# Attention keys and the row-selector matrix padded from 120 to 128 columns for the transposed score products

A Trainium2 kernel in raw Bass, reviewed for correctness before it was run.

## The reference

~~~python
import numpy as np
import jax
import jax.numpy as jnp
def _softmax(x, axis=-1):
    return jax.nn.softmax(x, axis=axis)
def _gelu(x):
    return jax.nn.gelu(x, approximate=True)
def _silu(x):
    return jax.nn.silu(x)
def _sigmoid(x):
    return jax.nn.sigmoid(x)
def _layernorm(x, axis=-1, eps=1e-05):
    m = jnp.mean(x, axis=axis, keepdims=True)
    v = jnp.var(x, axis=axis, keepdims=True)
    return (x - m) / jnp.sqrt(v + eps)
def _scatter_add(tgt, idx, src, axis=0):
    return tgt.at[idx].add(src)
def _segment_sum(src, seg, n):
    return jax.ops.segment_sum(src, seg, n)
kernel_name = 'mk_flamingo_gated_d1_seqx_r4_757078'
def setup_inputs(seed: int=0):
    np.random.seed(seed)
    _w = jnp.asarray
    def _rec_inputs():
        import jax
        import jax.numpy as jnp
        _rk = jax.random.key(seed)
        x = 7.22e-05 + 1 * jax.random.normal(jax.random.fold_in(_rk, 1), (8, 256, 256), jnp.float32)
        _lenS = 256 - jax.random.randint(jax.random.fold_in(_rk, 7), (8,), 0, max(1, 256 // 4) + 1, jnp.int32)
        _lenS2 = 120 - jax.random.randint(jax.random.fold_in(_rk, 8), (8,), 0, max(1, 120 // 4) + 1, jnp.int32)
        _ctx_1024P = jax.random.normal(jax.random.fold_in(_rk, 11), (8, 16, 256), jnp.float32)
        _ctx_1024c = jax.random.dirichlet(jax.random.fold_in(_rk, 511), 0.3 * jnp.ones((16,), jnp.float32), (8, 120))
        _ctx_1024t = jnp.einsum('bsk,bkd->bsd', _ctx_1024c, _ctx_1024P)
        _ctx_1024t = _ctx_1024t * jax.lax.rsqrt(jnp.mean(jnp.square(_ctx_1024t)) + 1e-12) * 0.953939
        ctx_1024 = 4.13588e-05 + 0.999923 * (_ctx_1024t + 0.3 * jax.random.normal(jax.random.fold_in(_rk, 611), (8, 120, 256), jnp.float32))
        _g = jax.random.normal(jax.random.fold_in(_rk, 9001), (2, 1), jnp.float32)
        _g = jnp.sign(_g) * jnp.maximum(jnp.abs(_g), 1.0) + (_g == 0) * 1.0
        g_xattn = _g[0]
        g_ffn = _g[1]
        return (x, ctx_1024, g_xattn, g_ffn)
    x, ctx_1024, g_xattn, g_ffn = _rec_inputs()
    def _L0_xattn_setup():
        import jax, jax.numpy as jnp
        import numpy as np
        HEADS = 16
        DIM_HEAD = 64
        DIM = 256
        CTX_DIM = 256
        INNER = HEADS * DIM_HEAD
        key = jax.random.key(seed)
        ks = jax.random.split(key, 6)
        b, n, m = (4, 512, 512)
        x = jax.random.normal(ks[0], (b, n, DIM), dtype=jnp.float32)
        context = jax.random.normal(ks[1], (b, m, CTX_DIM), dtype=jnp.float32)
        s = 0.02
        w_q = jax.random.normal(ks[2], (DIM, INNER), dtype=jnp.float32) * s
        w_kv = jax.random.normal(ks[3], (CTX_DIM, 2 * INNER), dtype=jnp.float32) * s
        w_out = jax.random.normal(ks[4], (INNER, DIM), dtype=jnp.float32) * s
        b_out = jnp.zeros((DIM,), dtype=jnp.float32)
        return {'x': x, 'context': context, 'w_q': w_q, 'w_kv': w_kv, 'w_out': w_out, 'b_out': b_out}
    _L0_xattn_all = _L0_xattn_setup()
    _L0_xattn_in = {k: v for k, v in _L0_xattn_all.items() if k in ('w_q', 'w_kv', 'w_out', 'b_out')}
    del _L0_xattn_all
    def _L0_ffn_setup():
        import jax, jax.numpy as jnp
        import numpy as np
        B, T, D = (2, 512, 256)
        E, DFF, TOPK = (8, 1024, 2)
        TEMPERATURE = 1.0
        key = jax.random.key(seed)
        k_x, k_w1, k_w2, k_r = jax.random.split(key, 4)
        x = jax.random.normal(k_x, (B, T, D), dtype=jnp.float32)
        W1 = jax.random.normal(k_w1, (E, DFF, D), dtype=jnp.float32) * 0.02
        W2 = jax.random.normal(k_w2, (E, D, DFF), dtype=jnp.float32) * 0.02
        Wr = jax.random.normal(k_r, (E, D), dtype=jnp.float32) * 0.02
        return {'x': x, 'W1': W1, 'W2': W2, 'Wr': Wr}
    _L0_ffn_all = _L0_ffn_setup()
    _L0_ffn_in = {k: v for k, v in _L0_ffn_all.items() if k in ('W1', 'W2', 'Wr')}
    del _L0_ffn_all
    return {'x': x, 'ctx_1024': ctx_1024, 'g_xattn': g_xattn, 'g_ffn': g_ffn, 'L0_xattn_w_q': _L0_xattn_in['w_q'], 'L0_xattn_w_kv': _L0_xattn_in['w_kv'], 'L0_xattn_w_out': _L0_xattn_in['w_out'], 'L0_xattn_b_out': _L0_xattn_in['b_out'], 'L0_ffn_W1': _L0_ffn_in['W1'], 'L0_ffn_W2': _L0_ffn_in['W2'], 'L0_ffn_Wr': _L0_ffn_in['Wr']}
def reference(x, ctx_1024, g_xattn, g_ffn, L0_xattn_w_q, L0_xattn_w_kv, L0_xattn_w_out, L0_xattn_b_out, L0_ffn_W1, L0_ffn_W2, L0_ffn_Wr):
    import jax
    import jax.numpy as jnp
    def _L0_xattn_ref(x, context, w_q, w_kv, w_out, b_out):
        import jax, jax.numpy as jnp
        import numpy as np
        HEADS = 16
        DIM_HEAD = 64
        DIM = 256
        CTX_DIM = 256
        INNER = HEADS * DIM_HEAD
        b, n, _ = x.shape
        m = context.shape[1]
        scale = DIM_HEAD ** (-0.5)
        q = (x @ w_q).reshape(b, n, HEADS, DIM_HEAD)
        kv = (context @ w_kv).reshape(b, m, 2, HEADS, DIM_HEAD)
        k, v = (kv[:, :, 0], kv[:, :, 1])
        attn = jnp.einsum('bnhd,bmhd->bhnm', q, k) * scale
        attn = jax.nn.softmax(attn, axis=-1)
        out = jnp.einsum('bhnm,bmhd->bnhd', attn, v).reshape(b, n, INNER)
        return out @ w_out + b_out
    def _L0_ffn_ref(x, W1, W2, Wr):
        import jax, jax.numpy as jnp
        import numpy as np
        B, T, D = (2, 512, 256)
        E, DFF, TOPK = (8, 1024, 2)
        TEMPERATURE = 1.0
        logits = jnp.einsum('btd,ed->bte', x, Wr)
        probs = jax.nn.softmax(logits / TEMPERATURE, axis=-1)
        topk_vals, topk_idx = jax.lax.top_k(probs, TOPK)
        router_weights = topk_vals / topk_vals.sum(-1, keepdims=True)
        one_hot = jax.nn.one_hot(topk_idx, E, dtype=x.dtype)
        gate = jnp.einsum('btk,btke->bte', router_weights, one_hot)
        h = jax.nn.silu(jnp.einsum('btd,efd->btef', x, W1))
        y = jnp.einsum('btef,edf->bted', h, W2)
        out = jnp.einsum('bte,bted->btd', gate, y)
        return out
    x = x + jnp.tanh(g_xattn[0]) * _L0_xattn_ref(_layernorm(x, axis=-1), ctx_1024, L0_xattn_w_q, L0_xattn_w_kv, L0_xattn_w_out, L0_xattn_b_out)
    x = x + jnp.tanh(g_ffn[0]) * _L0_ffn_ref(_layernorm(x, axis=-1), L0_ffn_W1, L0_ffn_W2, L0_ffn_Wr)
    return x
_drawn_inputs = setup_inputs
def setup_inputs(seed=0):
    import zlib
    import numpy as np
    out = dict(_drawn_inputs(seed))
    spreads = {'L0_xattn_b_out': (0.0, 0.1)}
    factors = {'L0_xattn_w_q': 8.0}
    for name, (base, spread) in spreads.items():
        noise = np.random.default_rng([zlib.crc32(name.encode()), seed]).standard_normal(out[name].shape)
        drawn = base * np.exp(spread * noise) if base else spread * noise
        out[name] = jnp.asarray(drawn.astype(out[name].dtype))
    for name, factor in factors.items():
        out[name] = (out[name] * factor).astype(out[name].dtype)
    return out
~~~

## The kernel before

This version passed the check below.

Parts that the change does not touch are left out, as marked.

~~~python
from contextlib import ExitStack
import numpy as np
import concourse.bass as bass
from concourse import mybir
ALU = mybir.AluOpType
ACT = mybir.ActivationFunctionType
AX = mybir.AxisListType
F32 = mybir.dt.float32
F16 = mybir.dt.float16
BF16 = mybir.dt.bfloat16
I32 = mybir.dt.int32
U32 = mybir.dt.uint32
P = 128
B, N, D = 8, 256, 256
M = 120
HEADS, DH = 16, 64
INNER = HEADS * DH
E, DFF = 8, 1024
T = B * N
B_TOKENS = N
KC = D // P
NT = N // P
TT = T // P
PAIRS = HEADS // 2
HP = PAIRS // 2
UNITS = 4
IC = INNER // P
FC = DFF // P
TOPK = 2
TILES = TOPK * T // P + E - 1
BLOCKS = T // P
ENTRY = 16
XG = 4
EARLY_B = 5
EARLY = (TOPK * EARLY_B * B_TOKENS - E * (P - 1) + P - 1) // P
LISTED = 10
EPS = 1e-5
UP_W = 2.0 ** 14
UP_X = 2.0 ** 10
DOWN_Q = 2.0 ** -18
DOWN_KV = 2.0 ** -23
UP_H = 2.0 ** 6
LN_UP_P = float(np.log(4096.0))
EXPONENT = 0x7F800000
HALF_EXPONENT = float(127 << 22)
UP_W_OVER = float((2 * 127 + 14) << 23)
RSQRT_MAGIC = float(0x5F3759DF)
RSQRT_MAGIC_HALF = float(0x5F3759DF - (1 << 22) - (1 << 30))
PRODUCT_ORDER = (("Awq", 4), ("Q3", 2), ("X2T", -1), ("Q1", 2), ("LG", -1), ("FE", -2), ("Ka", 2), ("Vb", 1), ("OT0a", 0),
# ... lines 50 to 52 left out
FULL_ORDER = (("Awq", 4), ("Q3", 2), ("X2T", -1), ("Q1", 2), ("LG", -1), ("FE", -2), ("Ka", 2), ("Vb", 1), ("OT0a", 0),
# ... lines 54 to 56 left out
HIGH_ORDER = (("Q3", 1), ("Q1", 1), ("Ka", 1), ("Vb", 0), ("OT0a", -1), ("OT1b", -1), ("OT0b", -1), ("Kb", 1),
              ("Q2", 1), ("XT", 2), ("OT1a", 0), ("Va", 1), ("Q0", 2),)
FREE_ORDER = (("OT0b", -1), ("RK", -2), ("Q2", 1), ("PJ1", -1), ("XT", 2), ("PJ0", -1), ("Awk", 2), ("MT0", 1),
# ... lines 60 to 62 left out
JOB_BANKS = 3
WEIGHT_PARTS = 4
RESTS = ((NT, 4), (NT + 4, TT - NT - 4))
SUMS = (1, 3,)
IDENT, CONSTS = 5, 8
BOUNDS = ("Actx", "Awk", "Awq", "A3")
FOUND = ("FE", "FL")
ONCE = {**{name: 0 for name in BOUNDS}, "FE": EARLY_B - 1, "FL": B - 1}
PIECES = (((M, B * M),), ((0, INNER // 2), (INNER // 2, INNER)), ((0, INNER // 2), (INNER // 2, INNER)),
# ... lines 72 to 101 left out
JOBS = Jobs()
def run_tiles(eng, step):
    for t in range(LISTED, TILES - 1):
        step(t, t % 2, (t + 1) % XG, (t + 1) // XG, False)
    step(TILES - 1, (TILES - 1) % 2, None, None, True)
class Chain:
    def __init__(self, eng, sem):
# ... lines 109 to 113 left out
def build(nc, x, ctxT, wq, wkv, wo, bo, gx, gf, w1, w2, wr, out, xn2_dram, table, w1_dram):
    ctx = ExitStack()
    with ctx:
        def sem(name):
            return ctx.enter_context(nc.semaphore(name))
        def sb(name, shape, dt, scope=ctx):
            return scope.enter_context(nc.sbuf_tensor(name, shape, dt))
        w2s = sb("w2s", [P, E, 2, FC, D], F16)
        stage = [sb(f"stage{i}", [P, 2048], F32) for i in range(2)]
        ident = sb("ident", [P, P], F32)
        upper = sb("upper", [P, P], F16)
        ones = sb("ones", [P, P], F16)
        iota8 = sb("iota8", [P, E], F32)
        token = sb("token", [P, TT], F32)
# ... lines 128 to 136 left out
        row_id = sb("row_id", [P, 1], F32)
        tile_id = sb("tile_id", [P, TILES + 1], F32)
        base = [sb(f"base{i}", [P, E], F32) for i in range(2)]
        onesb = sb("onesb", [P, P], BF16)
        diag = sb("diag", [P, 2, P + 1], BF16)
        amc = sb("amc", [P, 2 * E], F32)
        pw12 = sb("pw12", [P, 2, E], F32)
        upw = [sb(f"upw{i}", [P, 2], F32) for i in range(2)]
        small8 = sb("small8", [P, 12, E], F32)
        small8i = sb("small8i", [P, 2, E], I32)
        blk = [sb(f"blk{i}", [P, 1], I32) for i in range(2)]
        expert_of = sb("expert_of", [P, TILES], I32)
        z_scale = sb("z_scale", [P, TILES], F32)
        h_scale = sb("h_scale", [P, TILES], F32)
        y_scale = sb("y_scale", [P, TILES], F32)
        row_of = sb("row_of", [P, TILES], I32)
        gate_y = sb("gate_y", [P, TILES], F32)
        expert_f = sb("expert_f", [P, TILES], F32)
        found = sb("found", [P, ENTRY * P], F32)
        by_expert = sb("by_expert", [P, TILES - EARLY, E], F32)
        one_hot = sb("one_hot", [P, TILES - EARLY, E], F32)
        att = ctx.enter_context(ExitStack())
        qT, kT = [None] * 2, [None] * 2
        def heads(i):
            qT[i] = sb(f"qT{i}", [P, 2, PAIRS, N], F16, att)
            kT[i] = sb(f"kT{i}", [P, 2, PAIRS, M], F16, att)
        w1_hi = sb("w1_hi", [P, KC * DFF], F16, att)
        wkvs = sb("wkvs", [P, 2, KC, 2 * INNER], F16, att)
        ctxs = sb("ctxs", [P, 2, KC, B * M], F16, att)
        ln_a = sb("ln_a", [P, 4, TT], F32, att)
        mv = sb("mv", [P, TT, 2], F32, att)
        ln_scale = sb("ln_scale", [P, TT], F32, att)
        ln_shift = sb("ln_shift", [P, TT], F32, att)
        wqs = sb("wqs", [P, 2, KC, INNER], F16, att)
        heads(0)
        v = [sb("v0", [M, 2, HEADS, DH + 1], F16, att), None]
        stats = sb("stats", [P, TT, 6], F32, att)
        xin = sb("xin", [P, NT, D], F32, att)
        xnT = sb("xnT", [P, 2, KC, N], F16, att)
        heads(1)
        v[1] = sb("v1", [M, 2, HEADS, DH + 1], F16, att)
        pT = [sb(f"pT{i}", [M, 2, 2, 2 * N], F16, att) for i in range(2)]
        sel = sb("sel", [P, HP, M], BF16, att)
        mT = sb("mT", [P, 2, N], BF16, att)
        nmp = [sb(f"nmp{i}", [P, NT, P], BF16, att) for i in range(2)]
        identb = sb("identb", [P, P], BF16, att)
        pT32 = sb("pT32", [M, 2, 2 * N], F32, att)
        wos = sb("wos", [P, 2, IC, D], F16, att)
        wrs = sb("wrs", [P, KC, E], F32, att)
        bout = sb("bout", [P, D], F32, att)
        xres = [sb(f"xres{i}", [P, D], F32, att) for i in range(NT)]
        o = [sb(f"o{i}", [P, INNER], F32, att) for i in range(NT)]
        oT = [sb(f"oT{i}", [P, 2, IC, P], F16, att) for i in range(NT)]
        x2 = [sb(f"x2_{i}", [P, D], F32, att) for i in range(NT)]
        xn2 = [sb(f"xn2_{i}", [P, D], F32, att) for i in range(NT)]
        xn2T = sb("xn2T", [P, NT, KC, P], F32, att)
        rsum = [sb(f"rsum{i}", [P, 4], F32, att) for i in range(NT)]
        stats2 = sb("stats2", [P, NT, 6], F32, att)
        mv2 = sb("mv2", [P, NT, 2], F32, att)
        ln_b = sb("ln_b", [P, 4, NT], F32, att)
        minus_half = sb("minus_half", [P, TT], F32, att)
        top = sb("top", [P, NT, 8], F32, att)
        chosen = sb("chosen", [P, NT, TOPK, E], F32, att)
        mask = sb("mask", [P, NT, E], F16, att)
        slot_e = sb("slot_e", [P, NT, E], F32, att)
        slot_m = chosen
        slot = [sb(f"slot{i}", [P, NT, TOPK], I32, att) for i in range(2)]
        ratio = sb("ratio", [P, 2, NT], F32, att)
        entry = [sb(f"entry{i}", [P, NT, TOPK, ENTRY], F32, att) for i in range(2)]
        att.close()
        xsT = [sb(f"xsT{i}", [P, 2, KC, P], F16) for i in range(2)]
        yt = [sb(f"yt{i}", [P, D], F32) for i in range(XG)]
        w1_tile = [sb(f"w1_tile{i}", [P, 2, KC, DFF], F16) for i in range(XG)]
        hT = [sb(f"hT{i}", [P, 2, FC, P], F16) for i in range(2)]
        hf = [sb(f"hf{i}", [P, DFF], F32) for i in range(2)]
        xg = [sb(f"xg{i}", [P, D], F32) for i in range(XG)]
        raw = w2s[:].rearrange("p e s c d -> p (e s c d)").bitcast(F32)
# ... lines 214 to 221 left out
        def pb(name):
            return ctx.enter_context(nc.psum_tensor(name, [P, 512], F32))
        max_pair = ctx.enter_context(nc.psum_tensor("max_pair", [P, 2, 512], F32))
        max_bank = [max_pair[:, i, :] for i in range(2)]
        st_bank = [pb(f"st_bank{i}") for i in range(2)]
        o_bank = pb("o_bank")
        j_bank = [pb(f"j_bank{i}") for i in range(JOB_BANKS)]
        s_bank, z_bank, y_bank = max_bank, st_bank, o_bank
        ident_done = sem("ident_done")
        const_done = sem("const_done")
# ... lines 232 to 242 left out
        xres_in = [sem(f"xres_in{i}") for i in range(NT)]
        zero_done = sem("zero_done")
        scales_done = sem("scales_done")
        ctx32_done = sem("ctx32_done")
# ... lines 247 to 307 left out
        def w2_part(e, part, c, n=512):
            return w2s[:, e, part].rearrange("p c d -> p (c d)")[:, c:c + n]
        w1_lo = stage[0][:].bitcast(F16).rearrange("p (k c) -> p k c", c=1024)[:, :, 0:512]
        RAWS = (raw_ctx, raw_k, raw_q, raw_v, raw_o)
        def half(i, part, lo, hi):
# ... lines 313 to 316 left out
        def _(sp):
            loaded = {(0, 0), (1, 0)}
            def first_time(what, n):
                if (what, n) in loaded:
                    return False
                loaded.add((what, n))
                return True
            def load_x(b):
                if not 0 < b < B or not first_time("x", b):
# ... lines 326 to 429 left out
        def _(pool):
# ... lines 431 to 434 left out
            pool.memset(diag[:, :, P:P + 1], 1e-30).then_inc(ident_done, 1)
            pool.iota(seg[:], [[T, E]], base=0, channel_multiplier=0,
                      allow_small_or_imprecise_dtypes=True).then_inc(ident_done, 1)
            pool.wait_ge(pool_chain, 1)
            chain.n = 1
            pool.affine_select(out=ident[:], in_=ident[:], compare_op=ALU.not_equal, fill=1.0, base=0,
                               pattern=[[-1, P]], channel_multiplier=1).then_inc(ident_done, 1)
            def norm_factors(b, part):
                if b:
# ... lines 444 to 461 left out
            def constants(b):
                if b:
                    return
                pool.memset(upper[:], 1.0).then_inc(pool_chain, 1)
                pool.memset(ones[:], 1.0).then_inc(const_done, 1)
                pool.iota(iota8[:], [[1, E]], base=0, channel_multiplier=0,
                          allow_small_or_imprecise_dtypes=True).then_inc(const_done, 1)
                pool.iota(token[:], [[P, TT]], base=0, channel_multiplier=1,
                          allow_small_or_imprecise_dtypes=True).then_inc(const_done, 1)
                pool.iota(row_id[:], [[0, 1]], base=0, channel_multiplier=1,
                          allow_small_or_imprecise_dtypes=True).then_inc(const_done, 1)
                pool.iota(tile_id[:], [[1, TILES + 1]], base=0, channel_multiplier=0,
                          allow_small_or_imprecise_dtypes=True).then_inc(const_done, 1)
                pool.memset(pad, 0.0).then_inc(pool_chain, 1)
                pool.memset(sel[:], 0.0).then_inc(pool_chain, 1)
                chain.n += 3
                pool.wait_ge(pool_chain, chain.n)
                for h in range(2):
                    ins = pool.iota(pad[64 * h:64 * h + 64, :, 0], [[1, 64]], base=T + 64 * h, channel_multiplier=0,
                                    allow_small_or_imprecise_dtypes=True)
                    if h == 0:
                        chain.link(ins)
                ins.then_inc(const_done, 1)
                pool.wait_ge(const_done, CONSTS - 2)
                pool.affine_select(out=upper[:], in_=upper[:], compare_op=ALU.is_gt, fill=0.0, base=0,
                                   pattern=[[1, P]], channel_multiplier=-1).then_inc(const_done, 1)
                for row in (0, 4, 64, 68):
                    ins = pool.affine_select(out=sel[:], in_=sel[:], compare_op=ALU.not_equal, fill=1.0, base=-row,
                                             pattern=[[-1, HP], [0, M]], channel_multiplier=1)
                    if row < 68:
                        chain.link(ins)
                ins.then_inc(const_done, 1)
                pool.wait_ge(const_done, CONSTS)
            def p_low(b, u, h):
                if not 0 <= b < B:
                    return
                g = UNITS * b + u
                pool.wait_ge(exp_done[h], g + 1)
                pool.tensor_tensor(pT[g % 2][:, 1, h, :], pT32[:, h, :], pT[g % 2][:, 0, h, :],
                                   ALU.subtract).then_inc(pT_low[h], 1)
            def residual(b, t):
                if not 0 <= b < B:
                    return
                pool.wait_ge(xres_in[t], 16 * (b + 1))
                if b == 0:
                    pool.wait_ge(tanh_done, 2)
                pool.tensor_tensor(xres[t][:], xres[t][:], bout[:], ALU.add).then_inc(xb_done[t], 1)
            def scatter(b, t):
                if not 0 <= b < B:
                    return
                if t == 0:
                    pool.wait_ge(route_done, b + 1)
                    if b == 0:
                        pool.wait_ge(table_in, 96)
# ... lines 516 to 656 left out
        def _(act):
# ... lines 658 to 667 left out
                    nc.scalar.activation(amax[:, 0:1], logit_scale[:], ACT.Silu)
            def weight_high(b, i, j):
                if b:
                    return
                lo, hi = PIECES[i][j]
                act.wait_ge(up_done[min(i, 3)], 1 if i < 3 else i - 2)
                nc.scalar.activation(half(i, 0, lo, hi), RAWS[i][:, :, lo:hi], ACT.Copy,
                                     scale=up[:, i:i + 1]).then_inc(w_high[i][j], 1)
            def bank_full(name, b):
                act.wait_ge(job_full, JOBS.fulled(name, b))
                return j_bank[JOBS.bank(name, b)]
            def x_high(b):
                if not 0 < b < B:
                    return
                if b > 1:
                    for q in range(4):
                        act.wait_ge(job_full, JOBS.fulled(f"Q{q}", b - 1))
                src = bank_full("XT", b)
                nc.scalar.activation(xnT[:, 0].rearrange("p k n -> p (k n)"), src[:], ACT.Copy).then_inc(job_high, 1)
            def k_high(b, i):
                if not 0 <= b < B:
                    return
                if b >= 2:
                    act.wait_ge(st_full, UNITS * (b - 2) + 2 * i + 2)
                src = bank_full("K" + "ab"[i], b)
                nc.scalar.activation(kT[b % 2][:, 0, 4 * i:4 * i + 4, :], src[:, 0:4 * M].rearrange("p (c m) -> p c m", m=M),
                                     ACT.Copy, scale=DOWN_KV).then_inc(job_high, 1)
            def v_high(b, i):
                if not 0 <= b < B:
                    return
                if b >= 2:
                    act.wait_ge(av_full, 2 * (UNITS * (b - 2) + 2 * i + 2))
                src = bank_full("V" + "ab"[i], b)
                nc.scalar.activation(v[b % 2][:, 0, 8 * i:8 * i + 8, 0:DH], src[0:M, :].rearrange("p (h d) -> p h d", d=DH),
                                     ACT.Copy, scale=DOWN_KV).then_inc(job_high, 1)
            def q_high(b, q):
                if not 0 <= b < B:
                    return
                if b >= 2:
                    act.wait_ge(st_full, UNITS * (b - 2) + 2 * (q // 2) + 2)
                src = bank_full(f"Q{q}", b)
                nc.scalar.activation(qT[b % 2][:, 0, 2 * q:2 * q + 2, :], src[:].rearrange("p (c n) -> p c n", c=2),
                                     ACT.Copy, scale=DOWN_Q).then_inc(job_high, 1)
            def o_high(b, t, i):
                if not 0 <= b < B:
                    return
                if b:
                    act.wait_ge(job_full, JOBS.fulled(f"PJ{t}", b - 1))
                src = bank_full(f"OT{t}" + "ab"[i], b)
                nc.scalar.activation(oT[t][:, 0, 4 * i:4 * i + 4, :], src[:].rearrange("p (c n) -> p c n", c=4),
                                     ACT.Copy).then_inc(job_high, 1)
            def exps(b, u, h):
                if not 0 <= b < B:
                    return
                g = UNITS * b + u
                act.wait_ge(st_full, g + 1)
                if g == 0:
                    act.wait_ge(zero_done, 7)
                    act.wait_ge(scales_done, 1)
                if g:
                    act.wait_ge(pT_low[h], g)
                if g >= 2:
                    act.wait_ge(av_full, 2 * (g - 1))
                nc.scalar.activation(pT32[:, h, :], st_bank[h][0:M, :], ACT.Exp, bias=exp_bias[0:M], scale=logit_scale[0:M])
                nc.scalar.activation(pT[g % 2][:, 0, h, :], st_bank[h][0:M, :], ACT.Exp, bias=exp_bias[0:M],
                                     scale=logit_scale[0:M]).then_inc(exp_done[h], 1)
            def gate_ratio(b):
                if not 0 <= b < B:
                    return
                act.wait_ge(gap_done, b + 1)
                if b:
                    act.wait_ge(route_done, b)
                for t in range(NT):
                    ins = nc.scalar.activation(ratio[:, 0, t:t + 1], top[:, t, 0:1], ACT.Exp, scale=-1.0, bias=top[:, t, 1:2])
                ins.then_inc(ratio_done, 1)
            def norm_x(b):
                if not 0 <= b < B:
                    return
                act.wait_ge(norm_scales, 1 + (b > 0) + (b > 2))
                if b:
                    act.wait_ge(job_full, JOBS.fulled("XT", b - 1))
                act.wait_ge(xin_in, 16 * (b + 1))
                for t in range(NT):
# ... lines 751 to 833 left out
            def hidden(t, a, par):
# ... lines 835 to 839 left out
                elif t == 0 and a == 0:
                    act.wait_ge(st_full, UNITS * (B - 1))
                    act.wait_ge(max_full, 4 * (B - 1))
                    act.wait_ge(av_full, 2 * UNITS * (B - 1))
                cols = slice(512 * a, 512 * a + 512)
                nc.scalar.activation(hf[par][:, cols], z_bank[a][:], ACT.Silu,
                                     scale=z_scale[:, bass.ds(t, 1)]).then_inc(silu_done, 1)
                used = None if early else t - 1 if isinstance(t, int) else act.to_reg(t - 1)
                later(silu_done, t, a)
                if not early:
                    act.wait_ge(y_full, used)
                nc.scalar.activation(hT[par][:, 0, 4 * a:4 * a + 4, :], hf[par][:, cols].rearrange("p (c n) -> p c n", c=4),
                                     ACT.Copy, scale=h_scale[:, bass.ds(t, 1)]).then_inc(h_high, 1)
            def tile_high(b, t):
# ... lines 854 to 923 left out
                tile_hidden(p - 20, 9, 0)
                tile_hidden(p - 1, 2, 0)
                split_high(p + 1, 0, 1)
                tile_hidden(p - 6, 3, 1)
                tile_high(p - 5, 5)
                q_high(p + 2, 0)
                tile_hidden(p - 8, 5, 1)
                tile_high(p - 9, 8)
                tile_high(p - 8, 7)
                tile_hidden(p - 8, 6, 0)
                tile_hidden(p - 7, 4, 0)
            def step(t, par, buf, before, last):
                if not last:
                    xs_part(t + 1, 1 - par)
                for a in range(2):
                    hidden(t, a, par)
            run_tiles(act, step)
        @block.vector
        def _(dve):
            chain = Chain(dve, dve_chain)
            for i in range(2):
                for h in range(2):
                    nc.vector.memset(v[i][:, h, :, DH:DH + 1], 1.0 - h).then_inc(zero_done, 1)
            for i in range(2):
                nc.vector.memset(nmp[i][:], 0.0).then_inc(zero_done, 1)
            nc.vector.memset(exp_bias[:], LN_UP_P).then_inc(zero_done, 1)
            nc.vector.memset(x2[1][:], 0.0).then_inc(spare_zero, 1)
            def constants(b):
                if b:
                    return
                dve.wait_ge(ident_done, IDENT)
                nc.vector.tensor_copy(identb[:], ident[:]).then_inc(zero_done, 1)
                for i in range(2):
                    chain.link(nc.vector.memset(entry[i][:], 0.0))
                chain.link(nc.vector.tensor_copy(base[0][:], seg[:]))
            def x_stats(b, part):
                if b:
                    return
                if part == 0:
                    dve.wait_ge(xin_in, 16)
                    src, t0, n, done = xin, 0, NT, stats0_done
                else:
                    dve.wait_ge(x_all_in[part - 1], 16)
                    t0, n = RESTS[part - 1]
                    src, done = x_rest[part - 1], stats_done[part - 1]
                for t in range(n):
                    ins = nc.vector.bn_stats(stats[:, t0 + t, :], src[:, t, :])
                chain.link(ins)
                for t in range(n):
                    ins = nc.vector.bn_aggr(mv[:, t0 + t, :], stats[:, t0 + t, :])
                ins.then_inc(done, 1)
            def weight_max(b, i):
# ... lines 976 to 979 left out
                chain.link(nc.vector.tensor_reduce(amax[:, i:i + 1], src.rearrange("p k n -> p (k n)"), AX.X, ALU.max,
                                                   apply_absolute_value=True))
                dve.wait_ge(ident_done, IDENT)
                nc.vector.tensor_scalar(diag5[:, i, :], ident[:], amax[:, i:i + 1], None, ALU.mult).then_inc(bound_done[min(i, 3)], 1)
# ... lines 984 to 1031 left out
            def all_max(name, b, dst):
# ... lines 1033 to 1035 left out
                dve.wait_ge(job_free, JOBS.freed(name, b))
            def low(dst, src, high, scale, inc):
                if scale == 1.0:
                    ins = nc.vector.tensor_tensor(dst, src, high, ALU.subtract)
                else:
                    ins = nc.vector.scalar_tensor_tensor(out=dst, in0=src, scalar=scale, in1=high,
                                                         op0=ALU.mult, op1=ALU.subtract)
                if inc is not None:
                    ins.then_inc(inc, 1)
            def bank_high(name, b):
                dve.wait_ge(job_high, JOBS.highed(name, b))
                return j_bank[JOBS.bank(name, b)]
            def bank_full(name, b):
                dve.wait_ge(job_full, JOBS.fulled(name, b))
                return j_bank[JOBS.bank(name, b)]
            def x_low(b):
                if not 0 <= b < B:
                    return
                if b == 0:
                    src = bank_full("XT", b)
                    dve.wait_ge(up_done[2], 1)
                    nc.vector.tensor_scalar(xnT32, src[:], up[:, 2:3], None, ALU.mult).then_inc(job_free, 1)
                    return
                src = bank_high("XT", b)
                low(xnT[:, 1].rearrange("p k n -> p (k n)"), src[:], xnT[:, 0].rearrange("p k n -> p (k n)"), 1.0, job_free)
            def k_low(b, i):
                if not 0 <= b < B:
                    return
                src = bank_high("K" + "ab"[i], b)
                low(kT[b % 2][:, 1, 4 * i:4 * i + 4, :], src[:, 0:4 * M].rearrange("p (c m) -> p c m", m=M),
                    kT[b % 2][:, 0, 4 * i:4 * i + 4, :], DOWN_KV, job_free)
            def v_low(b, i):
                if not 0 <= b < B:
                    return
                src = bank_high("V" + "ab"[i], b)
                low(v[b % 2][:, 1, 8 * i:8 * i + 8, 0:DH], src[0:M, :].rearrange("p (h d) -> p h d", d=DH),
                    v[b % 2][:, 0, 8 * i:8 * i + 8, 0:DH], DOWN_KV, job_free)
            def q_low(b, q):
                if not 0 <= b < B:
                    return
                src = bank_high(f"Q{q}", b)
                low(qT[b % 2][:, 1, 2 * q:2 * q + 2, :], src[:].rearrange("p (c n) -> p c n", c=2),
                    qT[b % 2][:, 0, 2 * q:2 * q + 2, :], DOWN_Q, job_free)
            def o_low(b, t, i):
                if not 0 <= b < B:
                    return
                src = bank_high(f"OT{t}" + "ab"[i], b)
                low(oT[t][:, 1, 4 * i:4 * i + 4, :], src[:].rearrange("p (c n) -> p c n", c=4), oT[t][:, 0, 4 * i:4 * i + 4, :],
                    1.0, job_free)
            def max_rows(b, hf):
                if not 0 <= b < B:
                    return
                if b:
                    dve.wait_ge(st_full, UNITS * (b - 1) + 2 * hf + 2)
                src = bank_full(f"MT{hf}", b)
                nc.vector.tensor_copy(mT[:, hf, :], src[:, 0:N]).then_inc(job_free, 1)
            def add_residual(b, t):
                if not 0 <= b < B:
# ... lines 1094 to 1175 left out
            def row_max(b, c):
                if not 0 <= b < B:
                    return
                hf, t = c // 2, c % 2
                both = max_bank[0][:, HP * M:HP * M + 8 * NT].rearrange("p (t k) -> p t k", t=NT)
                dve.wait_ge(max_full, 4 * b + c + 1)
                if b:
                    dve.wait_ge(job_full, JOBS.fulled(f"MT{hf}", b - 1))
                ins = nc.vector.tensor_reduce(both[:, t].rearrange("p (h c) -> p h c", h=2),
                                              max_pair[:, :, 0:HP * M].rearrange("p h (c m) -> p h c m", c=HP), AX.X, ALU.max,
                                              negate=True)
                if t == 0:
                    ins.then_inc(max_read, 1)
                    return
                chain.link(ins)
                halves = nmp[hf][:].rearrange("p t (h c) -> p (t h) c", h=2)
                both = both.rearrange("p t (h c) -> p (t h) c", h=2)
                chain.link(nc.vector.tensor_copy(halves[:, :, 0:4], both))
# ... lines 1194 to 1297 left out
            def h_split(t, a, par):
                dve.wait_ge(h_high, t * 2 + a + 1)
                nc.vector.scalar_tensor_tensor(out=hT[par][:, 1, 4 * a:4 * a + 4, :],
                                               in0=hf[par][:, 512 * a:512 * a + 512].rearrange("p (c n) -> p c n", c=4),
                                               scalar=h_scale[:, bass.ds(t, 1)], in1=hT[par][:, 0, 4 * a:4 * a + 4, :],
                                               op0=ALU.mult, op1=ALU.subtract).then_inc(h_low, 1)
# ... lines 1304 to 1447 left out
        def _(pe):
# ... lines 1449 to 1464 left out
            def filler(n):
                for _ in range(n):
                    pe.matmul(o_bank[:, 0:P], onesb[:], onesb[:], start=True, stop=True)
            def x_T(b):
                if not 0 <= b < B:
# ... lines 1470 to 1532 left out
            def o_T(b, t, i):
# ... lines 1534 to 1540 left out
                ins.then_inc(job_full, 1)
            def max_T(b, hf):
                if not 0 <= b < B:
                    return
                dst = bank_free(f"MT{hf}", b)
                pe.wait_ge(max_read, 4 * b + 2 * hf + 2)
                for t in range(NT):
                    ins = pe.matmul(dst[:, t * P:(t + 1) * P], nmp[hf][:, t, :], identb[:], start=True, stop=True)
                ins.then_inc(job_full, 1)
            def weight_maxima(q):
# ... lines 1551 to 1553 left out
                pe.wait_ge(diag_done, q + 1)
                pe.matmul(dst[:, 0:2 * (P + 1)], onesb[:], diag[:].rearrange("p i n -> p (i n)"), start=True,
                          stop=True).then_inc(job_full, 1)
            def attn_maxima(b, i):
                if b:
# ... lines 1559 to 1562 left out
                pe.wait_ge(bound_done[i], n)
                pe.matmul(dst[:, 0:n * P], onesb[:], diag5[:, i:i + n, :].rearrange("p i n -> p (i n)"), start=True,
                          stop=True).then_inc(job_full, 1)
            def out_product(b, t, i):
                if not 0 <= b < B:
# ... lines 1568 to 1601 left out
            def ranks(b):
                if not 0 <= b < B:
                    return
                dst = bank_free("RK", b)
                pe.wait_ge(mask_done, b + 1)
                pe.matmul(dst[:, 0:E], upper[:], mask[:, 0, :], start=True, stop=True)
                pe.matmul(dst[:, E:2 * E], ones[:], mask[:, 0, :], start=True, stop=False)
                pe.matmul(dst[:, E:2 * E], upper[:], mask[:, 1, :], start=False, stop=True)
                for t in range(NT):
                    ins = pe.matmul(dst[:, 2 * E:3 * E], ones[:], mask[:, t, :], start=(t == 0), stop=(t == 1))
                ins.then_inc(job_full, 1)
            def row_scores(b, n):
                if not 0 <= b < B:
                    return
                hf, t = n // 2, n % 2
                if b == 0 and n:
                    filler(24)
                if 4 * b + n:
                    pe.wait_ge(max_read, 4 * b + n)
                for name in (("Ka", "Q0", "Q1"), ("Kb", "Q2", "Q3"))[hf]:
                    pe.wait_ge(job_free, JOBS.freed(name, b))
                qs, ks = qT[b % 2], kT[b % 2]
                for c in range(HP):
                    pair = HP * hf + c
                    for a, d in ((0, 0), (0, 1), (1, 0)):
                        for h in range(2):
                            r = slice(64 * h, 64 * h + 64)
                            ins = pe.matmul(max_bank[h][:, c * M:(c + 1) * M], qs[r, a, pair, t * P:(t + 1) * P],
                                            ks[r, d, pair, :], start=(a + d == 0), stop=(a == 1))
                ins.then_inc(max_full, 1)
            def col_scores(b, u):
                if not 0 <= b < B:
                    return
                g, hf = UNITS * b + u, u // 2
                if g:
                    for h in range(2):
                        pe.wait_ge(exp_done[h], g)
                else:
                    pe.wait_ge(zero_done, 8)
                    pe.wait_ge(const_done, CONSTS)
                pe.wait_ge(job_free, JOBS.freed(f"MT{hf}", b))
                qs, ks = qT[b % 2], kT[b % 2]
                for i in range(2):
                    pair, cols = 2 * u + i, slice(i * N, i * N + N)
                    for a, d in ((0, 0), (0, 1), (1, 0)):
                        for h in range(2):
                            r = slice(64 * h, 64 * h + 64)
                            pe.matmul(st_bank[h][0:M, cols], ks[r, a, pair, :], qs[r, d, pair, :], start=(a + d == 0), stop=False)
                    for h in range(2):
                        r = slice(64 * h, 64 * h + 64)
                        ins = pe.matmul(st_bank[h][0:M, cols], sel[r, pair % HP, :], mT[r, hf, :], start=False, stop=True)
                ins.then_inc(st_full, 1)
            def values(b, u, t):
                if not 0 <= b < B:
                    return
                g = UNITS * b + u
                for h in range(2):
                    pe.wait_ge(pT_low[h], g + 1)
                pe.wait_ge(job_free, JOBS.freed(("Va", "Vb")[u // 2], b))
                if 2 * g + t:
                    pe.wait_ge(norm_done, 2 * g + t)
                ps = pT[g % 2]
                for h in range(2):
                    for i in range(2):
                        c, head = 2 * h + i, 2 * (2 * u + i) + h
                        n = i * N + t * P
                        ins = three(o_bank[:, c * (DH + 1):(c + 1) * (DH + 1)], [lambda a: ps[:, a, h, n:n + P]],
                                    [lambda a: v[b % 2][:, a, head, :]])
                ins.then_inc(av_full, 1)
            def find_T(b, late):
                if b != (EARLY_B, B)[late] - 1:
                    return
                n = (EARLY, TILES - EARLY)[late]
                dst = bank_free(FOUND[late], b)
                pe.wait_ge(found_in, 16 * (1 + late))
                f = found[0:n, :].rearrange("t (r c) -> t r c", c=ENTRY)
# ... lines 1678 to 1825 left out
INPUTS = ("x", "ctxT", "wq", "wkv", "wo", "bo", "gx", "gf", "w1", "w2", "wr")
def kernel(x, ctx_1024, g_xattn, g_ffn, L0_xattn_w_q, L0_xattn_w_kv, L0_xattn_w_out, L0_xattn_b_out, L0_ffn_W1, L0_ffn_W2,
# ... lines 1828 to 1844 left out
    }
    nc = bacc.Bacc("TRN2", target_bir_lowering=False, num_devices=1, dynamic_dma_scratch_size=8192)
    arrays = {f"in_{name}": np.ascontiguousarray(layout[name]) for name in INPUTS}
    args = [nc.dram_tensor(f"in_{name}", arrays[f"in_{name}"].shape, F32, kind="ExternalInput").ap() for name in INPUTS]
    out = nc.dram_tensor("out", (T + P, D), F32, kind="ExternalOutput").ap()
    xn2_dram = nc.dram_tensor("xn2", (T + P, D), F32, kind="Internal").ap()
    table = nc.dram_tensor("table", (P * (P + 1), ENTRY), F32, kind="Internal").ap()
    w1_dram = nc.dram_tensor("w1_split", (E, P, 2, KC, DFF), F16, kind="Internal").ap()
# ... lines 1853 to 1856 left out
~~~

## The change

The transposed scores load 120-column stationary operands from `kT` and `sel`. Padding both to 128 columns makes every such load a full-width, non-fp32 weight load, which qualifies for fast weight load. The eight extra key columns are zeroed once at start-up. The score products then write all 128 partitions of `st_bank`, while every consumer still reads only the first 120 rows.

~~~diff
--- before.py
+++ after.py
@@ -158,9 +158,9 @@
         att = ctx.enter_context(ExitStack())
         qT, kT = [None] * 2, [None] * 2
         def heads(i):
             qT[i] = sb(f"qT{i}", [P, 2, PAIRS, N], F16, att)
-            kT[i] = sb(f"kT{i}", [P, 2, PAIRS, M], F16, att)
+            kT[i] = sb(f"kT{i}", [P, 2, PAIRS, P], F16, att)
         w1_hi = sb("w1_hi", [P, KC * DFF], F16, att)
         wkvs = sb("wkvs", [P, 2, KC, 2 * INNER], F16, att)
         ctxs = sb("ctxs", [P, 2, KC, B * M], F16, att)
         ln_a = sb("ln_a", [P, 4, TT], F32, att)
@@ -175,9 +175,9 @@
         xnT = sb("xnT", [P, 2, KC, N], F16, att)
         heads(1)
         v[1] = sb("v1", [M, 2, HEADS, DH + 1], F16, att)
         pT = [sb(f"pT{i}", [M, 2, 2, 2 * N], F16, att) for i in range(2)]
-        sel = sb("sel", [P, HP, M], BF16, att)
+        sel = sb("sel", [P, HP, P], BF16, att)
         mT = sb("mT", [P, 2, N], BF16, att)
         nmp = [sb(f"nmp{i}", [P, NT, P], BF16, att) for i in range(2)]
         identb = sb("identb", [P, P], BF16, att)
         pT32 = sb("pT32", [M, 2, 2 * N], F32, att)
@@ -486,9 +486,9 @@
                 pool.affine_select(out=upper[:], in_=upper[:], compare_op=ALU.is_gt, fill=0.0, base=0,
                                    pattern=[[1, P]], channel_multiplier=-1).then_inc(const_done, 1)
                 for row in (0, 4, 64, 68):
                     ins = pool.affine_select(out=sel[:], in_=sel[:], compare_op=ALU.not_equal, fill=1.0, base=-row,
-                                             pattern=[[-1, HP], [0, M]], channel_multiplier=1)
+                                             pattern=[[-1, HP], [0, P]], channel_multiplier=1)
                     if row < 68:
                         chain.link(ins)
                 ins.then_inc(const_done, 1)
                 pool.wait_ge(const_done, CONSTS)
@@ -689,9 +689,9 @@
                     return
                 if b >= 2:
                     act.wait_ge(st_full, UNITS * (b - 2) + 2 * i + 2)
                 src = bank_full("K" + "ab"[i], b)
-                nc.scalar.activation(kT[b % 2][:, 0, 4 * i:4 * i + 4, :], src[:, 0:4 * M].rearrange("p (c m) -> p c m", m=M),
+                nc.scalar.activation(kT[b % 2][:, 0, 4 * i:4 * i + 4, 0:M], src[:, 0:4 * M].rearrange("p (c m) -> p c m", m=M),
                                      ACT.Copy, scale=DOWN_KV).then_inc(job_high, 1)
             def v_high(b, i):
                 if not 0 <= b < B:
                     return
@@ -721,9 +721,9 @@
                     return
                 g = UNITS * b + u
                 act.wait_ge(st_full, g + 1)
                 if g == 0:
-                    act.wait_ge(zero_done, 7)
+                    act.wait_ge(zero_done, 9)
                     act.wait_ge(scales_done, 1)
                 if g:
                     act.wait_ge(pT_low[h], g)
                 if g >= 2:
@@ -945,8 +945,10 @@
                 for h in range(2):
                     nc.vector.memset(v[i][:, h, :, DH:DH + 1], 1.0 - h).then_inc(zero_done, 1)
             for i in range(2):
                 nc.vector.memset(nmp[i][:], 0.0).then_inc(zero_done, 1)
+            for i in range(2):
+                nc.vector.memset(kT[i][:, :, :, M:P], 0.0).then_inc(zero_done, 1)
             nc.vector.memset(exp_bias[:], LN_UP_P).then_inc(zero_done, 1)
             nc.vector.memset(x2[1][:], 0.0).then_inc(spare_zero, 1)
             def constants(b):
                 if b:
@@ -1061,10 +1063,10 @@
             def k_low(b, i):
                 if not 0 <= b < B:
                     return
                 src = bank_high("K" + "ab"[i], b)
-                low(kT[b % 2][:, 1, 4 * i:4 * i + 4, :], src[:, 0:4 * M].rearrange("p (c m) -> p c m", m=M),
-                    kT[b % 2][:, 0, 4 * i:4 * i + 4, :], DOWN_KV, job_free)
+                low(kT[b % 2][:, 1, 4 * i:4 * i + 4, 0:M], src[:, 0:4 * M].rearrange("p (c m) -> p c m", m=M),
+                    kT[b % 2][:, 0, 4 * i:4 * i + 4, 0:M], DOWN_KV, job_free)
             def v_low(b, i):
                 if not 0 <= b < B:
                     return
                 src = bank_high("V" + "ab"[i], b)
@@ -1626,9 +1628,9 @@
                     for a, d in ((0, 0), (0, 1), (1, 0)):
                         for h in range(2):
                             r = slice(64 * h, 64 * h + 64)
                             ins = pe.matmul(max_bank[h][:, c * M:(c + 1) * M], qs[r, a, pair, t * P:(t + 1) * P],
-                                            ks[r, d, pair, :], start=(a + d == 0), stop=(a == 1))
+                                            ks[r, d, pair, 0:M], start=(a + d == 0), stop=(a == 1))
                 ins.then_inc(max_full, 1)
             def col_scores(b, u):
                 if not 0 <= b < B:
                     return
@@ -1636,21 +1638,21 @@
                 if g:
                     for h in range(2):
                         pe.wait_ge(exp_done[h], g)
                 else:
-                    pe.wait_ge(zero_done, 8)
+                    pe.wait_ge(zero_done, 10)
                     pe.wait_ge(const_done, CONSTS)
                 pe.wait_ge(job_free, JOBS.freed(f"MT{hf}", b))
                 qs, ks = qT[b % 2], kT[b % 2]
                 for i in range(2):
                     pair, cols = 2 * u + i, slice(i * N, i * N + N)
                     for a, d in ((0, 0), (0, 1), (1, 0)):
                         for h in range(2):
                             r = slice(64 * h, 64 * h + 64)
-                            pe.matmul(st_bank[h][0:M, cols], ks[r, a, pair, :], qs[r, d, pair, :], start=(a + d == 0), stop=False)
+                            pe.matmul(st_bank[h][:, cols], ks[r, a, pair, :], qs[r, d, pair, :], start=(a + d == 0), stop=False)
                     for h in range(2):
                         r = slice(64 * h, 64 * h + 64)
-                        ins = pe.matmul(st_bank[h][0:M, cols], sel[r, pair % HP, :], mT[r, hf, :], start=False, stop=True)
+                        ins = pe.matmul(st_bank[h][:, cols], sel[r, pair % HP, :], mT[r, hf, :], start=False, stop=True)
                 ins.then_inc(st_full, 1)
             def values(b, u, t):
                 if not 0 <= b < B:
                     return
~~~

## The check

The check is the build for the chip, then a run in the instruction-level simulator with its race detector on. The run must end, and the outputs must be finite and agree with the reference within bounds. The ways it can end:

A. it passes
B. a data race: two accesses to the same memory (SBUF, PSUM or DRAM) that nothing orders, a PSUM bank conflict among them
C. a semaphore race: a wait that different increments can meet, or an increment or clear that is not ordered with a wait and can change what the wait sees
D. deadlock or hang: instructions wait on each other for ever, whether the build finds the cycle, the simulator stops, or the run times out
E. NaN or inf turns up in an output or on the way
F. wrong values: finite, but they differ from the reference by more than the check allows
G. a read of memory that was never written or still holds another tile's data, or an access out of bounds
H. the build refuses the kernel: no space, an operand or instruction that the hardware rules do not allow, or a check of the builder such as low-precision accumulation
I. the chip stops the program with an error

## The review, before the run

**SBUF space.** Each `kT` grows from 3840 to 4096 bytes per partition and `sel` from 960 to 1024, so 576 bytes are added in all. Summing the visible allocations before the change gives about 95,590 bytes outside `att` and 124,176 inside, or 219,764. With 224 KiB active and `dynamic_dma_scratch_size=8192`, 221,184 bytes should be available. That leaves about 840 bytes after the change for the nine hidden allocation lines, alignment and builder constants. The names that must live there (`seg`, `exp_bias`, `logit_scale`, `amax`, `up`) are small. `diag5` would cost 1280 bytes if it had its own tensor. In that case the old version would have had only 140 bytes for everything else, so it is more likely a view, as `pad` and `xnT32` are. This place deserves the least trust.

**Overlay of feed-forward buffers on `att`.** Everything after `kT[0]` up to `kT[1]` moves by 256 bytes, so the aliasing must be redone. Offsets are from the start of `att`.
- `hT[1]` (43008–47104) still covers the tail of `qT[0]` and the front of `kT[0]`.
- `hf[0]` (47104–51200) still covers the rest of `kT[0]` and the front of `v[0]`.
- `hf[1]` (51200–55296) covers `v[0]`, `stats` and `xin`, as before. It newly reaches the last 32 bytes of the high half of `v[0]`. The wait `act.wait_ge(av_full, 2 * UNITS * (B - 1))` before tile 0 covers every batch-6 read of that buffer.
- `xg[0..3]` still meet the end of `xin`, then `xnT`, then pairs 0 to 3 of the high half of `qT[1]`. Down to the k-chunk or pair, the same slices overlap.
- The feed-forward buffers end at 59392, inside `qT[1]`, so `kT[1]` and later tensors are not overlaid.

No buffer pair without an existing ordering appears.

**`zero_done` counts.** DVE increments in program order: four for `v`, two for `nmp`, two for `kT`, one for `exp_bias` (the 9th) and one for `identb` (the 10th). `act.wait_ge(zero_done, 9)` therefore covers `exp_bias`, and `pe.wait_ge(zero_done, 10)` covers `identb` and both pads. The old pair was 7 and 8, so no other visible increment is missing. A hidden wait on this semaphore could still hold an old number, but the visible readers of `exp_bias` and `identb` do not need one.

**`kT` pads.** `nc.vector.memset(kT[i][:, :, :, M:P], 0.0)` covers both halves, all pairs and both buffers. `k_high` and `k_low` write `0:M` only, so the pads stay zero across all eight batches. Their bytes are disjoint from the memset. The key writes also follow it, because the first K product depends on the scaled context, and that waits on `up_done`, which follows later DVE work. The first full-width read in `col_scores` follows the wait for 10.

**`sel`.** `pool.memset(sel[:], 0.0)` covers the wider tensor, and the pattern `[[-1, HP], [0, P]]` matches its new shape. PE waits `const_done` at `CONSTS` before reading it.

**PSUM.** `st_bank[h][:, cols]` adds partitions 120–127, in a quadrant already written. The bank is shared with `z_bank`, but the competing instructions already overlapped on rows 0–119, so every ordering they need exists. `exps` still reads `st_bank[h][0:M, :]` after `st_full`, and the next write waits on `exp_done`. The accumulation groups are unchanged: the `sel` product closes pair 0 before pair 1 starts.

**Shapes and operand rules.** The stationary operand is now 64 rows by 128 columns, the same as the `qs` operand in `row_scores`. The output is 128 partitions by 256 columns in one bank. `row_scores` slices `0:M` for its moving operand, so its `c * M` layout holds. The Trainium skill's TensorE page, "TensorE: Matmul & The Clock Gate", gives fast weight load for 128 non-fp32 weights, so the purpose is sound.

**Numerics.** Rows 0–119 receive identical products. Rows 120–127 hold only the negated maximum, which is finite and never read.

**Deadlock.** The new memsets wait on nothing, and the raised counts are reached unconditionally.

Chances: A 0.86, B 0.03, C 0.01, D 0.01, E 0.01, F 0.01, G 0.02, H 0.05, I 0.00.

Forecast: A

## The result

The version passed the check. It also gave the right result on a Trainium2 chip.

## Which parts matter

Each of these was run through the same check:

- the change without its part at lines 693 to 725 (from `nc.scalar.activation(kT[b % 2][:, 0, 4 * i:4 * i + 4, :], src[:, 0:4 *`) of the kernel before: was refused by the build ("AssertionError: activation free size mismatch: AP[0] has 512 elements per partition, AP[1] has 480 elements per partition /   line 1855, in kernel: build(nc, *args, out, xn2_dram, table, w1_dram) /   line 656, in build: @block.scalar")
- the change without its part at lines 1065 to 1630 (from `low(kT[b % 2][:, 1, 4 * i:4 * i + 4, :], src[:, 0:4 * M].rearrange("p `) of the kernel before: was refused by the build ("AssertionError: scalar_tensor_tensor free size mismatch: AP[0] has 512 elements per partition, AP[1] has 480 elements per partition /   line 941, in build: @block.vector /   line 1413, in _: k_low(p + 2, 0)")
- the change without its part at lines 1640 to 1652 (from `pe.wait_ge(zero_done, 8)`) of the kernel before: was refused by the build ("AssertionError: matmul output partition dimension mismatch: expected 128 (lhsT free dimension), but got 120 /   line 1855, in kernel: build(nc, *args, out, xn2_dram, table, w1_dram) /   line 1449, in build: @block.tensor")

## Why

The change holds because the wider operands add only output partitions that nobody reads. Each new writer also comes before its reader.

**Pads of `kT`.** DVE writes them once with `nc.vector.memset(kT[i][:, :, :, M:P], 0.0).then_inc(zero_done, 1)`, over both halves, all pairs and both buffers. `k_high` and `k_low` write only `0:M`, so no batch's key writes disturb the zeros. PE first reads full width in `col_scores`, after `pe.wait_ge(zero_done, 10)`. Even wrong pad values would reach only output partitions 120 to 127, because a stationary column feeds its own output partition.

**Counts.** The increments in DVE order are four for `v`, two for `nmp`, two for `kT`, one for `exp_bias` and one for `identb`. Nine covers `exp_bias` and ten covers everything. A slip would be to insert the memsets and keep 7 and 8: a count of 7 would then be met before `exp_bias` is written, so that wait would no longer guard it. Other waits on the path might still have, since `exps` also waits on `st_full`, and `col_scores` waits for the `MT` bank that DVE frees later. Not run.

**`st_bank`.** The products now write `st_bank[h][:, cols]`, while `exps` still reads `st_bank[h][0:M, :]`. The write waits for `exp_done[h]` at `g`, the read for `st_full` at `g + 1`. On the Trainium skill's page "PSUM — Partial Sum Buffer", the accumulate bits go by 32-partition quadrant, so partitions 120 to 127 already belonged to the region the old product cleared and set. The `sel` product ends one pair's group before the next pair starts.

**Shapes.** All three runs with a part left out were refused by the build:
- Without the `k_high` part, the activation had 512 elements per partition against 480: four pairs of 128 against four of 120.
- Without the `k_low` part, `scalar_tensor_tensor` had the same mismatch.
- Without the `col_scores` part, the builder reported "expected 128 (lhsT free dimension), but got 120".

So those slices had to change together with the tensor. Each refused part also held other edits: the wait for 9, the `0:M` in `row_scores`, and the wait for 10. The build stopped at a shape first, so these runs say nothing about those edits.

**Space and overlay.** `kT` and `sel` add 576 bytes per partition, and the build accepted them. From the visible allocations, the tensors from `v[0]` up to `kT[1]` move by 256 bytes. `hf[1]` then begins 32 bytes before the end of the high half of `v[0]`. The last batch to use `v[0]` is batch 6, and `act.wait_ge(av_full, 2 * UNITS * (B - 1))` waits for 56, which is seven batches of eight. The race detector passed the whole layout.

**Not settled.** No run omits the pad memsets, keeps the old counts, or narrows `sel` alone. Whether the start-up memsets fall on any view set up in the lines left out is shown only by the clean run as a whole. Whether the wider load is faster was not shown.

## On a chip

The version gave the right result on a Trainium2 chip, so values are settled for that run. A simulator pass alone would leave open whether the 128-column load takes the fast path and saves time. The Trainium skill's page "TensorE: Matmul & The Clock Gate" states the condition for fast weight load, but no timing is shown.

## The review in hindsight

The forecast of A was right. The deciding steps were the listing of the `zero_done` increments in program order, which made 9 and 10 the exact new positions of `exp_bias` and `identb`, and the check that every consumer still stops at row or column `M`.

The overlay arithmetic was worth doing: it found the 32 bytes of `v[0]` newly under `hf[1]` and closed them with the `av_full` wait. The place named least trustworthy, SBUF space, was sensible given the narrow margin, and the build accepted it.

One point was left thinner than the rest. For the start-up memsets the review checked their order against the key writes, whose bytes are disjoint anyway, but did not ask whether the memsets could land on start-up data viewed through the same bytes. The passing run, with no race and right values, answers that.

## What to carry to other kernels

When a tensor is padded, follow every use of its full slice: the three refused builds show that writers and outputs must change with it. A shape refusal tests only shapes, so semaphore counts and initial values need their own check. Recount any semaphore that gains increments in the middle of a sequence and compare each wait with the position of the write it guards. Where later tensors share the same memory, work out the new offsets and find the wait that covers each new overlap.
